# A change to a kernel

A Trainium2 kernel in raw Bass. Each change is traced through the code before it is run; then its result is given, and at the end why.

## The inputs

From the reference program:

~~~python
kernel_name = 'mk_decoder_preln_d1_seqx_r8_259a26'
~~~

The reference program's inputs, by name, type and shape:

~~~text
x: float32 [32, 64, 256]
ctx_2048: float32 [32, 64, 256]
L0_attn_Wq: float32 [256, 256]
L0_attn_Wk: float32 [256, 256]
L0_attn_Wv: float32 [256, 256]
L0_attn_Wo: float32 [256, 256]
L0_xattn_Wq: float32 [256, 256]
L0_xattn_bq: float32 [256]
L0_xattn_Wkv: float32 [256, 512]
L0_xattn_bkv: float32 [512]
L0_xattn_Wp: float32 [256, 256]
L0_xattn_bp: float32 [256]
L0_ffn_gate: float32 [8, 256]
L0_ffn_expert_bias: float32 [8]
L0_ffn_w1: float32 [8, 128, 256]
L0_ffn_w2: float32 [8, 256, 128]
L0_ffn_w3: float32 [8, 128, 256]
L0_ffn_shared_w1: float32 [128, 256]
L0_ffn_shared_w2: float32 [256, 128]
L0_ffn_shared_w3: float32 [128, 256]
~~~

## The kernel

This version passes the check below. Parts that the changes do not touch are left out, as marked.

~~~python
from contextlib import ExitStack
import numpy as np
import concourse.bass as bass
from concourse import mybir
F32 = mybir.dt.float32
BF16 = mybir.dt.bfloat16
F16 = mybir.dt.float16
U16 = mybir.dt.uint16
I32 = mybir.dt.int32
ALU = mybir.AluOpType
ACT = mybir.ActivationFunctionType
AX = mybir.AxisListType
P = 128
D = 256
C = D // P
# ... lines 16 to 18 left out
E = 8
EG = 4
F = 128
# ... lines 22 to 25 left out
HALF = NTOK // 2
RING = 4
# ... lines 28 to 34 stand in the diff
LN255 = float(np.log(255.0))
MAGIC = 1.5 * 2.0 ** 23
FLOOR = 1e-8
MARK = 3e38
UNIT = 2.0 ** -24
class Tile:
    def __init__(self, idx):
        self.idx, self.par = idx, idx % 2
# ... lines 43 to 46 left out
    def exists(self):
        return 0 <= self.idx < T
    def count(self, n, extra=0):
        return self.idx * n + extra
    def due(self, n, extra=0):
        return self.idx * n + extra if self.idx * n + extra > 0 else None
# ... lines 53 to 73 left out
def layer_kernel(nc, a):
    with ExitStack() as ctx:
        def sb(name, shape, dt=F32):
            return ctx.enter_context(nc.sbuf_tensor(name, shape, dt))
        def sem(name):
            return ctx.enter_context(nc.semaphore(name))
        ident = sb("ident", [P, P])
        ident_bf = sb("ident_bf", [P, P], BF16)
        ident_f16 = sb("ident_f16", [P, P], F16)
        rope_cos = sb("rope_cos", [P, HD])
# ... lines 84 to 90 stand in the diff
        b_xq = sb("b_xq", [1, D])
# ... lines 92 to 97 left out
        w_gate = sb("w_gate", [P, C, E])
        b_expert = sb("b_expert", [P, E])
        w_s1 = sb("w_s1", [P, C, F])
        w_s3 = sb("w_s3", [P, C, F])
# ... lines 102 to 128 left out
        x_in = sb("x_in", [P, 2, D])
        x_one = sb("x_one", [P, 2, D])
        x_two = sb("x_two", [P, D])
        x_out = sb("x_out", [P, D])
        stats = sb("stats", [P, 3, 6])
        mean_var = sb("mean_var", [P, 3, 2])
        var_eps = sb("var_eps", [P, 3])
        rstd = sb("rstd", [P, 3])
        shift = sb("shift", [P, 3])
        normed = sb("normed", [P, 3, D])
        normed_t = sb("normed_t", [P, 3, C, P])
# ... lines 140 to 156 left out
        sum_wide = sb("sum_wide", [P, D])
# ... lines 158 to 171 stand in the diff
        shared_h = sb("shared_h", [F, P])
        tanh = early[:, 0:2 * D].rearrange("p (e q) -> p e q", e=EG)
        expert_h = early[:, 2 * D:4 * D].bitcast(BF16).rearrange("p (e q) -> p e q", e=E)
# ... lines 175 to 178 left out
        def own_bank(t):
            return bank[5 if t.idx < 2 else 7]
# ... lines 181 to 186 left out
        ps_score = ctx.enter_context(nc.psum_tensor("ps_score", [P, 2, 2, KEYS], F32))
        ps_pv = ctx.enter_context(nc.psum_tensor("ps_pv", [P, 512], F32))
        bank = {n: ctx.enter_context(nc.psum_tensor(f"ps_{n}", [P, 512], F32)) for n in (5, 6, 7)}
# ... lines 190 to 196 left out
        w_loaded = sem("w_loaded")
# ... lines 198 to 227 left out
        ln_shifted = [sem(f"ln_shifted{i}") for i in range(3)]
        ln_scaled = [sem(f"ln_scaled{i}") for i in range(3)]
        ln_done = [sem(f"ln_done{i}") for i in range(3)]
        ln_turned = [sem(f"ln_turned{i}") for i in range(3)]
        ln_kept = [sem(f"ln_kept{i}") for i in range(3)]
        qkv_made = sem("qkv_made")
# ... lines 234 to 245 left out
        one_done = sem("one_done")
# ... lines 247 to 252 left out
        sum_spread = sem("sum_spread")
# ... lines 254 to 257 left out
        two_done = sem("two_done")
        gate_made = sem("gate_made")
# ... lines 260 to 269 stand in the diff
        hidden_tanhed = sem("hidden_tanhed")
# ... lines 271 to 274 left out
        settled = sem("settled")
        def over(ap, n):
            return ap.unsqueeze(2).to_broadcast([P, ap.shape[1], n])
        block = ctx.enter_context(nc.Block())
        @block.sync
        def _(sp):
            def load_x(t):
                if (due := (t + -1).due(1)) is not None:
                    sp.wait_ge(one_done, due)
                    sp.sem_inc(settled, 1)
                sp.dma_start(x_in[:, t.par, :], a["x"][bass.ds(t.idx, 1)].rearrange("o p d -> (o p) d")
                             ).then_inc(x_loaded[t.par], 16)
            load_x(Tile(0))
            for buf, name in ((ident, "ident"), (w_qkv, "w_qkv"), (rope_cos, "rope_cos"), (rope_sin, "rope_sin")):
                sp.dma_start(buf[:], a[name]).then_inc(qkv_loaded, 16)
            for buf, name in ((w_kv, "w_kv"), (b_k, "b_k"), (b_v, "b_v")):
                sp.dma_start(buf[:], a[name]).then_inc(kv_loaded, 16)
            for q in range(T // 4):
# ... lines 293 to 299 stand in the diff
            for n, name in enumerate(("w_1", "w_3", "w_2")):
                if n > 0:
                    sp.wait_ge(stage_cast, n)
                sp.dma_start(w_stage, a[name]).then_inc(stage_loaded, 16)
            def store(t):
                sp.wait_ge(out_done, t.count(1, 1))
                sp.sem_inc(settled, 1)
                sp.dma_start(a["out"][bass.ds(t.idx, 1)].rearrange("o p d -> (o p) d"), x_out[:]
                             ).then_inc(stored, 16)
            def turn(h, t):
                n = t.count(H, h)
                sp.wait_ge(prob_ready, n + 1)
                sp.sem_inc(settled, 1)
                if n == 0:
                    sp.wait_ge(v_turned, T // 4)
                    sp.sem_inc(settled, 1)
                if n == 2:
                    sp.wait_ge(stage_cast, 3)
                    sp.sem_inc(settled, 1)
                if (due := t.due(H, h - KEPT + 1)) is not None:
# ... lines 320 to 332 stand in the diff
            sp.wait_ge(stored, 16 * T)
        @block.gpsimd
        def _(pool):
# ... lines 336 to 338 left out
            pool.wait_ge(const_made, 2)
# ... lines 340 to 346 stand in the diff
                    ).then_inc(ln_scaled[kind], 1)
                pool.wait_ge(ln_scaled[kind], t.count(2, 1))
                pool.sem_inc(settled, 1)
                pool.tensor_tensor(rstd[:, kind:kind + 1], var_eps[:, kind:kind + 1], minus_half[:],
# ... lines 351 to 370 stand in the diff
                pool.tensor_tensor(hs[:], hs[:], over(hs_max[:], H), ALU.subtract).then_inc(hs_shift, 1)
            def norm_ho(t):
# ... lines 373 to 379 left out
                pool.tensor_tensor(ho_n[:], ho[:], over(hs_inv[:], HD), ALU.mult).then_inc(ho_done, 1)
            def spread_sums(t):
# ... lines 382 to 386 left out
                for c in range(C):
# ... lines 388 to 448 stand in the diff
                if (due := t.due(8)) is not None:
# ... lines 450 to 452 left out
                sn = rope_sin[:].rearrange("p (i j) -> p i j", j=2).unsqueeze(1).to_broadcast([P, 2 * H, HD // 2, 2])
                for j in range(2):
                    pool.tensor_tensor(out[:, :, :, j], sw[:, :, :, 1 - j], sn[:, :, :, j], ALU.mult
                        ).then_inc(rope_done, 1)
                pool.tensor_tensor(qk_rot[:], qk[:], rope_cos[:].unsqueeze(1).to_broadcast([P, 2 * H, HD]),
                                   ALU.mult).then_inc(rope_done, 1)
                pool.wait_ge(rope_done, t.count(4, 3))
                pool.sem_inc(settled, 1)
                pool.tensor_tensor(qk_rot[:], qk_rot[:], qk_sin[:], ALU.add).then_inc(rope_done, 1)
            def multiply(i, t, a_, b_):
# ... lines 463 to 465 left out
                pool.tensor_tensor(product[:, i % 2], a_, b_, ALU.mult).then_inc(multiplied, 1)
# ... lines 467 to 498 left out
            def body(t):
# ... lines 500 to 522 left out
                if a.exists():
# ... lines 524 to 528 left out
                    score_products(2, a)
# ... lines 530 to 548 stand in the diff
                    fold(G, a)
# ... lines 550 to 594 left out
        def _(act):
# ... lines 596 to 639 left out
            def ln_apply(kind, t):
                act.wait_ge(ln_shifted[kind], t.count(1, 1))
                if kind > 0:
                    act.wait_ge((one_done, two_done)[kind - 1], t.count(1, 1))
                if (due := t.due(1)) is not None:
                    act.wait_ge(ln_turned[kind], due)
                x = (x_in[:, t.par, :], x_one[:, t.par, :], x_two[:])[kind]
                act.activation(normed[:, kind, :], x, ACT.Identity, bias=shift[:, kind:kind + 1],
                               scale=rstd[:, kind:kind + 1]).then_inc(ln_done[kind], 1)
            def ln_keep(kind, t):
# ... lines 650 to 658 stand in the diff
                if i == 0:
                    if (due := t.due(4)) is not None:
                        act.wait_ge(rope_done, due)
                    act.copy(qk[:].rearrange("p h d -> p (h d)"), bank[6][:, :]).then_inc(qkv_kept, 1)
                else:
                    if (due := t.due(8)) is not None:
                        act.wait_ge(multiplied, due)
                    act.copy(v_tok[:].rearrange("p d h -> p h d"), heads(own_bank(t)[:, 0:D])).then_inc(qkv_kept, 1)
            def head_exp(t):
# ... lines 668 to 672 left out
                act.activation(hs_exp[:], hs[:], ACT.Exp, scale=HD ** -0.5).then_inc(hs_exped, 1)
# ... lines 674 to 715 left out
            def keep_xo(t):
# ... lines 717 to 719 left out
                act.copy(xo_raw[:].rearrange("p c q -> p (c q)"), ps_pv[:, 0:D]).then_inc(xo_kept, 1)
            def keep_one(t):
# ... lines 722 to 724 left out
                act.copy(x_one[:, t.par, :], one_bank(t)[:, 0:D]).then_inc(one_done, 1)
            def keep_two(t):
                act.wait_ge(ln_stat[2], t.count(2, 1))
                if (due := t.due(1)) is not None:
                    act.wait_ge(out_done, due)
# ... lines 730 to 736 stand in the diff
                act.wait_ge(shared_made, t.count(1, 1))
# ... lines 738 to 749 stand in the diff
                    act.wait_ge(hidden_chain, due)
                act.activation(tanh[:].rearrange("p e q -> p (e q)"), bank[(5, 7)[i]][:, :], ACT.Tanh, scale=0.5
                               ).then_inc(hidden_tanhed, 1)
            def body(t):
                a, n, m, o = t + 2, t + 1, t + -1, t + -2
# ... lines 755 to 762 stand in the diff
                        head_exp(n)
                    if h >= TURN and t.exists() and not by_dma(h - TURN):
# ... lines 765 to 776 stand in the diff
                        gate_tanhs(m)
                    if a.exists() and h == 6:
                        keep_qkv(1, a)
                    if a.exists() and h == 4 + behind:
# ... lines 781 to 783 left out
                    if n.exists() and h == 7 + late:
# ... lines 785 to 790 stand in the diff
                        shared_tanhs(m)
                    if t.exists():
# ... lines 793 to 805 stand in the diff
            act.wait_ge(kv_loaded, 16 * 3)
# ... lines 807 to 813 stand in the diff
                if u == 7:
                    keep_qkv(0, second)
                    keep_qkv(1, second)
# ... lines 817 to 824 stand in the diff
            keep_values(2)
# ... lines 826 to 828 left out
        def _(dve):
            def quantise_keys(u):
# ... lines 831 to 841 left out
                dve.tensor_tensor(kp, kp, over(k_inv[:], HD), ALU.mult).then_inc(k_chain, 1)
# ... lines 843 to 854 left out
            def low_part_of_keys(u):
# ... lines 856 to 858 left out
                dve.tensor_tensor(k_parts[:, r, :, :, 2, :].rearrange("p a h d -> p (a h) d"), kp,
                                  k_parts[:, r, :, :, 1, :].rearrange("p a h d -> p (a h) d"),
                                  ALU.subtract).then_inc(k_split, 1)
# ... lines 862 to 873 left out
            def value_maxima(c):
                dve.wait_ge(vt_kept, T // 4 * (c + 1))
# ... lines 876 to 882 stand in the diff
                dve.reciprocal(v_inv[:], v_scale[:]).then_inc(v_chain, 1)
                dve.wait_ge(v_chain, 4)
                for c in range(C):
                    dve.tensor_scalar(v_t[:, c, :], v_t[:, c, :], v_inv[:, c:c + 1], MAGIC, ALU.mult, ALU.add
                                      ).then_inc(v_chain, 1)
            def round_values():
                for c in range(C):
                    dve.wait_ge(v_chain, 5 + c)
                    dve.tensor_scalar(v_tq[:, c, :], v_t[:, c, :], MAGIC, None, ALU.subtract).then_inc(v_chain, 1)
# ... lines 892 to 980 left out
            def cross_sum(t):
# ... lines 982 to 984 left out
                dve.reciprocal(sum_inv[:], prob_sum[:, t.par, :]).then_inc(sum_inverted, 1)
            def cross_norm(t):
                dve.wait_ge(sum_turned, t.count(1, 1))
                dve.wait_ge(xo_kept, t.count(1, 1))
                if (due := t.due(1)) is not None:
# ... lines 990 to 1019 stand in the diff
                dve.wait_ge(chain, t.count(n, at + 1))
                dve.scalar_tensor_tensor(out=out, in0=th, scalar=0.5, in1=second, op0=ALU.mult, op1=ALU.mult
                                         ).then_inc(chain, 1)
            def shared_hidden(t):
# ... lines 1024 to 1026 left out
                silu_mul(t, shared_chain, 2, 0, shared_h[:], shared_tanh[:], bank[7][:, 0:P],
                         bank[7][:, P:2 * P])
            def expert_hidden(i, t):
                dve.wait_ge(hidden_tanhed, t.count(2, i + 1))
                dve.wait_ge(hidden_made, t.count(4, 2 * i + 2))
# ... lines 1032 to 1043 left out
            def loaded(t):
                dve.wait_ge(x_loaded[t.par], t.pairs(16, 16))
            def body(t):
                a, n, m, o = t + 2, t + 1, t + -1, t + -2
                late = 2 if t.starts() else 0
                behind = late // 2
                for h in range(H):
# ... lines 1051 to 1058 left out
                    if n.exists() and h == 13 + late:
                        largest_query(n)
# ... lines 1061 to 1067 stand in the diff
                    if n.exists() and not t.starts() and h == 6:
                        reduce_values(1, n)
# ... lines 1070 to 1092 left out
                    if a.exists() and h == 0:
                        loaded(a)
                        ln_gather(0, x_in[:, a.par, :], a)
                    if m.exists() and h == 11:
                        shared_hidden(m)
                    if n.exists() and h == 8 + late:
# ... lines 1099 to 1114 stand in the diff
            first, second = Tile(0), Tile(1)
            loaded(first)
            ln_gather(0, x_in[:, 0, :], first)
            ln_combine(0, first)
            dve.memset(routed_both[:].bitcast(F32), 0.0).then_inc(rows_set, 1)
# ... lines 1120 to 1153 left out
        def _(pe):
            def product_chunks(out, lhs, rhs, start=True, stop=True):
                for c in range(C):
                    mm = pe.matmul(out, lhs[c], rhs[c], start=start and c == 0, stop=stop and c == C - 1)
                return mm
            def turn_two(out, src):
                for c in range(C):
                    mm = pe.transpose(out[:, P * c:P * c + P], src[:, P * c:P * c + P], ident[:])
                return mm
            pe.wait_ge(qkv_loaded, 16 * 4)
            def key_product(u):
                if u - 2 > 0:
                    pe.wait_ge(k_split, u - 2)
                for i in range(2):
# ... lines 1168 to 1171 left out
                    mm = pe.matmul(o, ones_row[:], b_k[:], start=False, stop=True)
# ... lines 1173 to 1180 left out
            def turn_keys(t):
# ... lines 1182 to 1185 left out
                for j in range(H // 2):
                    mm = pe.transpose(ps_pv[:, :].bitcast(BF16)[:, P * j:P * j + P],
# ... lines 1188 to 1199 left out
            def turn_values(w):
# ... lines 1201 to 1204 left out
                for i in range(4):
                    for c in range(C):
                        t = 4 * w + i
                        mm = pe.transpose(out[:, D * i + P * c:D * i + P * c + P], v_tq[:, c, P * t:P * t + P],
# ... lines 1209 to 1218 left out
            def queries_or_keys(i, t):
                if (due := (t + -3).due(1)) is not None:
                    pe.wait_ge(out_done, due)
                if (due := t.due(2)) is not None:
                    pe.wait_ge(qkv_kept, due)
                pe.wait_ge(ln_kept[0], t.count(1, 1))
                mm = product_chunks(bank[6][:, D * i:D * i + D], [normed_t[:, 0, c, :] for c in range(C)],
                                    [w_qkv[:, c, D * i:D * i + D] for c in range(C)])
                if i == 1:
                    mm.then_inc(qkv_made, 1)
            def own_values(c, t):
                pe.wait_ge(ln_kept[0], t.count(1, 1))
                mm = pe.matmul(own_bank(t)[:, 0:D], normed_t[:, 0, c, :], w_qkv[:, c, 2 * D:3 * D], start=c == 0,
# ... lines 1232 to 1254 left out
            def q_turn(t):
                pe.wait_ge(q_chain, t.count(5, 5))
                for j in range(H // 2):
                    mm = pe.transpose(bank_bf[5][:, P * j:P * j + P],
# ... lines 1259 to 1267 left out
            def scores(h, i, t):
# ... lines 1269 to 1272 left out
                for b in range(2):
                    k0 = HALF * i + KEYS * b
                    mm = pe.matmul(ps_score[:, score_slot(n, i), b, :], queries[:, t.par, h // 2, h % 2, :],
                                   keys[:, h // 2, k0:k0 + KEYS], start=True, stop=True)
                mm.then_inc(score_made, 1)
            def turn(h, t):
# ... lines 1279 to 1282 left out
                for i in range(T):
                    mm = pe.transpose(out[:, P * i:P * i + P], prob[:, h % RING, P * i:P * i + P], ident_f16[:])
                mm.then_inc(turn_made, 1)
            def times_values(h, t):
# ... lines 1287 to 1297 left out
                for i in range(T):
                    for j in range(G):
                        mm = pe.matmul(out[j], beside_zeros(values, i, h + j), prob_t[:, t.count(H, h + j) % KEPT, i, :],
                                       start=(i == 0 and first), stop=(i == T - 1 and last))
                        if i == T - 1:
                            mm.then_inc(pv_done, 1)
            def sum_turn(t):
                pe.wait_ge(sum_spread, t.count(2, 2))
                for c in range(C):
                    mm = pe.transpose(bank[5][:, P * c:P * c + P], sum_wide[:, P * c:P * c + P], ident[:])
                mm.then_inc(sum_turned, 1)
            def xo_project(t):
# ... lines 1310 to 1314 left out
                pe.wait_ge(one_done, t.count(1, 1))
                out = bank[6][:, 0:D]
# ... lines 1317 to 1319 left out
            def gate_and_shared(i, t):
                xt = [normed_t[:, 2, c, :] for c in range(C)]
                if i == 0:
                    pe.wait_ge(ln_kept[2], t.count(1, 1))
                    product_chunks(bank[5][:, 0:E], xt, [w_gate[:, c, :] for c in range(C)]).then_inc(gate_made, 1)
                    if (t + 2).exists():
                        pe.wait_ge(one_done, (t + 2).count(1, 1))
# ... lines 1327 to 1347 stand in the diff
                    if (t + 2).exists():
                        pe.wait_ge(q_kept, (t + 2).count(2, 2))
                if i == 1 and j == 1:
                    pe.wait_ge(hidden_chain, t.count(4, 2))
                w = (w_1, w_3)[j]
                for e in range(EG):
                    mm = product_chunks(bank[b][:, P * e:P * e + P], [w[:, EG * i + e, c, :] for c in range(C)],
                                        [routed_t[:, EG * i + e, c, :] for c in range(C)])
                mm.then_inc(hidden_made, 1)
            def experts_out(t):
                pe.wait_ge(shared_chain, t.count(2, 2))
# ... lines 1359 to 1361 left out
                for e in range(E):
                    if e == EG:
                        pe.wait_ge(hidden_chain, t.count(4, 4))
                    mm = pe.matmul(out, expert_h[:, e, :], w_2[:, e, :], start=False, stop=(e == E - 1))
                mm.then_inc(moe_made, 1)
            def body(t):
                a, n, m, o = t + 2, t + 1, t + -1, t + -2
                late = 2 if t.starts() else 0
                behind = late // 2
                for h in range(H):
# ... lines 1372 to 1380 stand in the diff
                    if n.exists() and h == 12 + late:
                        ln_turn(1, n)
                    if m.exists() and h == 4:
# ... lines 1384 to 1390 stand in the diff
                    if n.exists() and h == 8 + late:
# ... lines 1392 to 1404 left out
                    if n.exists() and h == 13 + late:
                        q_turn(n)
                    if m.exists() and h == 10:
# ... lines 1408 to 1425 stand in the diff
                        times_values(0, t)
                    if n.exists() and h == 8 + late:
                        ho_project(n)
                    if h >= TURN and t.exists() and not by_dma(h - TURN):
                        turn(h - TURN, t)
                    if h < TURN and m.exists() and not by_dma(h - TURN):
# ... lines 1432 to 1439 stand in the diff
            ln_turn(0, first)
            queries_or_keys(0, first)
            queries_or_keys(1, first)
# ... lines 1443 to 1447 left out
            for u in range(T // 2 + 2):
# ... lines 1449 to 1455 stand in the diff
                    ln_turn(1, first)
# ... lines 1457 to 1460 left out
                if u == 6:
                    queries_or_keys(0, second)
                    queries_or_keys(1, second)
# ... lines 1464 to 1471 left out
def kernel(x, ctx_2048, L0_attn_Wq, L0_attn_Wk, L0_attn_Wv, L0_attn_Wo, L0_xattn_Wq, L0_xattn_bq,
# ... lines 1473 to 1488 left out
    arrays = {
# ... lines 1490 to 1500 left out
        "w_gate": chunked(np.asarray(L0_ffn_gate).T),
        "b_expert": np.broadcast_to(np.asarray(L0_ffn_expert_bias).reshape(1, E), (P, E)),
        "w_1": experts_in(L0_ffn_w1),
        "w_3": experts_in(L0_ffn_w3),
        "w_2": np.asarray(L0_ffn_w2).transpose(2, 0, 1),
        "w_s1": chunked(np.asarray(L0_ffn_shared_w1).T),
        "w_s3": chunked(np.asarray(L0_ffn_shared_w3).T),
        "w_s2": np.asarray(L0_ffn_shared_w2).T,
# ... lines 1509 to 1515 stand in the diff
    aps = {n: nc.dram_tensor(f"in_{n}", v.shape, F32, kind="ExternalInput").ap() for n, v in arrays.items()}
# ... lines 1517 to 1520 left out
~~~

## The check

Each version is built for the chip and then run in the instruction-level simulator with its race detector on. The run must end, and the outputs must be finite and agree with the reference within bounds. A version can fail by a data race, a semaphore race, a deadlock, NaN or inf, wrong values, a read of memory that it has not written, or a refusal by the build. The simulator fills memory that was never written with NaN and refuses most reads of bytes that still belong to an earlier tile.

## Change 1, to the kernel above

~~~diff
--- before.py
+++ after.py
@@ -28,7 +28,6 @@
 KEPT = 6
 LAG = 6
 TURN = 2
-POOL_NORMS = (0, 1, 2)
 BY_DMA = tuple(range(H))
 EPS = 1e-5
 FOLDED = (1, 2, 5, 6, 9, 10, 13, 14)
@@ -84,7 +83,6 @@
         rope_sin = sb("rope_sin", [P, HD])
         ones_row = sb("ones_row", [1, P])
         minus_half = sb("minus_half", [P, 1])
-        earlier = sb("earlier", [P, E, E])
         w_qkv = sb("w_qkv", [P, C, 3 * D])
         w_o = sb("w_o", [P, C, D])
         w_xq = sb("w_xq", [P, C, D])
@@ -158,14 +156,10 @@
         xo_raw = sb("xo_raw", [P, C, P])
         xo_t = sb("xo_t", [P, C, P])
         gate_tanh = sb("gate_tanh", [P, E])
-        gate = sb("gate", [P, 3, E])
-        ahead = sb("ahead", [P, E, E])
-        beats = sb("beats", [P, E, E])
-        ties = sb("ties", [P, E, E])
+        gate = sb("gate", [P, 4, E])
         routed_gate = sb("routed_gate", [P, E])
-        last_gate = sb("last_gate", [P, 4, E])
         routed_both = sb("routed_both", [P, 2, E * D], BF16)
-        gate_wide = routed_both[:, 0, :].bitcast(F32).rearrange("p (e q) -> p e q", e=E)
+        routed_tok = routed_both[:, 0, :].rearrange("p (e d) -> p e d", e=E)
         routed_t = routed_both[:, 1, :].rearrange("p (e c q) -> p e c q", e=E, c=C)
         k_parts = routed_both[:].rearrange("p r (a h b d) -> p r a h b d", a=2, h=H, b=4)
         shared_tanh = sb("shared_tanh", [F, P])
@@ -260,10 +254,8 @@
         shared_made = sem("shared_made")
         gate_tanhed = sem("gate_tanhed")
         gate_chain = sem("gate_chain")
-        last_chain = sem("last_chain")
-        gate_spread = sem("gate_spread")
-        gate_kept = sem("gate_kept")
-        routed_kept = sem("routed_kept")
+        routed_made = sem("routed_made")
+        routed_turned = sem("routed_turned")
         shared_tanhed = sem("shared_tanhed")
         shared_chain = sem("shared_chain")
         hidden_made = sem("hidden_made")
@@ -293,7 +285,7 @@
                 sp.dma_start(cond_t[:, :, KEYS * q:KEYS * q + KEYS], a["cond_t"][q]).then_inc(cond_loaded[q], 16)
             for buf, name in ((w_o, "w_o"), (w_xq, "w_xq"), (b_xq, "b_xq"), (w_p, "w_p"),
                               (b_p, "b_p"), (w_gate, "w_gate"), (b_expert, "b_expert"),
-                              (earlier, "earlier"), (w_s1, "w_s1"), (w_s3, "w_s3"),
+                              (w_s1, "w_s1"), (w_s3, "w_s3"),
                               (w_s2, "w_s2")):
                 sp.dma_start(buf[:], a[name]).then_inc(w_loaded, 16)
             load_x(Tile(1))
@@ -320,13 +312,23 @@
                     sp.wait_ge(pv_done, due)
                     sp.sem_inc(settled, 1)
                 sp.dma_start_transpose(prob_t[:, n % KEPT], prob[:, h % RING, :]).then_inc(prob_turned[n % KEPT], 16)
+            def turn_routed(t):
+                sp.wait_ge(routed_made, t.count(E, E))
+                sp.sem_inc(settled, 1)
+                if (due := t.due(4)) is not None:
+                    sp.wait_ge(hidden_made, due)
+                    sp.sem_inc(settled, 1)
+                sp.dma_start_transpose(routed_t.rearrange("p e c q -> p (e c) q"),
+                                       routed_tok.rearrange("p e d -> p (e d)")).then_inc(routed_turned, 16)
             def body(t):
                 for h in range(H):
+                    if (t + -1).exists() and h == 13:
+                        turn_routed(t + -1)
                     if t.exists() and by_dma(h):
                         turn(h, t)
                     if h == 9 and (t + 3).exists():
                         load_x(t + 3)
-                    if h == 4 and (t + -2).exists():
+                    if h == 5 and (t + -2).exists():
                         store(t + -2)
             load_x(Tile(2))
             over_tiles(body)
@@ -340,7 +342,7 @@
             def ln_scale(kind, t):
                 pool.wait_ge(ln_stat[kind], t.count(2, 2))
                 pool.sem_inc(settled, 1)
-                if kind not in POOL_NORMS and (due := t.due(1)) is not None:
+                if (due := t.due(1)) is not None:
                     pool.wait_ge(ln_done[kind], due)
                     pool.sem_inc(settled, 1)
                 pool.tensor_scalar(var_eps[:, kind:kind + 1], mean_var[:, kind, 1:2], EPS, None, ALU.add
@@ -351,20 +353,9 @@
                                    ALU.pow).then_inc(ln_scaled[kind], 1)
                 pool.wait_ge(ln_scaled[kind], t.count(2, 2))
                 pool.sem_inc(settled, 1)
-                if kind not in POOL_NORMS:
-                    pool.tensor_scalar(shift[:, kind:kind + 1], mean_var[:, kind, 0:1],
-                                       rstd[:, kind:kind + 1], -1.0, ALU.mult, ALU.mult
-                        ).then_inc(ln_shifted[kind], 1)
-                    return
-                if kind > 0:
-                    pool.wait_ge((one_done, two_done)[kind - 1], t.count(1, 1))
-                    pool.sem_inc(settled, 1)
-                if (due := t.due(1)) is not None:
-                    pool.wait_ge(ln_turned[kind], due)
-                    pool.sem_inc(settled, 1)
-                x = (x_in[:, t.par, :], x_one[:, t.par, :], x_two[:])[kind]
-                pool.tensor_scalar(normed[:, kind, :], x, mean_var[:, kind, 0:1], rstd[:, kind:kind + 1],
-                                   ALU.subtract, ALU.mult).then_inc(ln_done[kind], 1)
+                pool.tensor_scalar(shift[:, kind:kind + 1], mean_var[:, kind, 0:1],
+                                   rstd[:, kind:kind + 1], -1.0, ALU.mult, ALU.mult
+                    ).then_inc(ln_shifted[kind], 1)
             def shift_scores(t):
                 pool.wait_ge(hs_shift, t.count(2, 1))
                 pool.sem_inc(settled, 1)
@@ -388,61 +379,6 @@
                     of = sum_inv[:, 2 * G * c:2 * G * c + 2 * G].rearrange("p (j g) -> p g j", j=2)
                     pool.tensor_copy(sum_wide[:, P * c:P * c + P].rearrange("p (g j d) -> p g j d", g=G, j=2),
                                      of.unsqueeze(3).to_broadcast([P, G, 2, HD])).then_inc(sum_spread, 1)
-            def choose(t):
-                pool.wait_ge(gate_tanhed, t.count(1, 1))
-                pool.sem_inc(settled, 1)
-                if (due := t.due(2)) is not None:
-                    pool.wait_ge(gate_spread, due)
-                    pool.sem_inc(settled, 1)
-                sig, biased, rank = gate[:, 0, :], gate[:, 1, :], gate[:, 2, :]
-                mine = biased.unsqueeze(2).to_broadcast([P, E, E])
-                others = biased.unsqueeze(1).to_broadcast([P, E, E])
-                pool.tensor_scalar(sig, gate_tanh[:], 0.5, 0.5, ALU.mult, ALU.add).then_inc(gate_chain, 1)
-                pool.wait_ge(gate_chain, t.count(12, 1))
-                pool.sem_inc(settled, 1)
-                pool.tensor_tensor(biased, sig, b_expert[:], ALU.add).then_inc(gate_chain, 1)
-                pool.wait_ge(gate_chain, t.count(12, 2))
-                pool.sem_inc(settled, 1)
-                pool.tensor_tensor(ahead[:], others, mine, ALU.subtract).then_inc(gate_chain, 1)
-                pool.wait_ge(gate_chain, t.count(12, 3))
-                pool.sem_inc(settled, 1)
-                pool.tensor_scalar(ties[:], ahead[:], 0.0, None, ALU.is_equal).then_inc(gate_chain, 1)
-                pool.tensor_scalar(beats[:], ahead[:], 0.0, None, ALU.is_gt).then_inc(gate_chain, 1)
-                pool.wait_ge(gate_chain, t.count(12, 5))
-                pool.sem_inc(settled, 1)
-                pool.tensor_tensor(ties[:], ties[:], earlier[:], ALU.mult).then_inc(gate_chain, 1)
-                pool.wait_ge(gate_chain, t.count(12, 6))
-                pool.sem_inc(settled, 1)
-                pool.tensor_tensor(beats[:], beats[:], ties[:], ALU.add).then_inc(gate_chain, 1)
-                pool.wait_ge(gate_chain, t.count(12, 7))
-                pool.sem_inc(settled, 1)
-                pool.tensor_tensor(ties[:, :, 0:4], beats[:, :, 0:4], beats[:, :, 4:8], ALU.add
-                    ).then_inc(gate_chain, 1)
-                pool.wait_ge(gate_chain, t.count(12, 8))
-                pool.sem_inc(settled, 1)
-                pool.tensor_tensor(ties[:, :, 4:6], ties[:, :, 0:2], ties[:, :, 2:4], ALU.add
-                    ).then_inc(gate_chain, 1)
-                pool.wait_ge(gate_chain, t.count(12, 9))
-                pool.sem_inc(settled, 1)
-                pool.tensor_tensor(rank, ties[:, :, 4], ties[:, :, 5], ALU.add).then_inc(gate_chain, 1)
-                pool.wait_ge(gate_chain, t.count(12, 10))
-                pool.sem_inc(settled, 1)
-                pool.tensor_scalar(rank, rank, 2.0, None, ALU.is_lt).then_inc(gate_chain, 1)
-                pool.wait_ge(gate_chain, t.count(12, 11))
-                pool.sem_inc(settled, 1)
-                pool.tensor_tensor(routed_gate[:], rank, sig, ALU.mult).then_inc(gate_chain, 1)
-            def route(i, t):
-                pool.wait_ge(gate_kept, t.count(2, i + 1))
-                pool.sem_inc(settled, 1)
-                pool.wait_ge(ln_kept[2], t.count(1, 1))
-                pool.sem_inc(settled, 1)
-                if (due := t.due(4)) is not None:
-                    pool.wait_ge(hidden_made, due)
-                    pool.sem_inc(settled, 1)
-                pool.tensor_tensor(routed_t[:, EG * i:EG * i + EG],
-                                   normed_t[:, 2].unsqueeze(1).to_broadcast([P, EG, C, P]),
-                                   gate_wide[:, EG * i:EG * i + EG, :].unsqueeze(2).to_broadcast([P, EG, C, P]),
-                                   ALU.mult).then_inc(routed_kept, 1)
             def rope(t):
                 pool.wait_ge(qkv_kept, t.count(2, 1))
                 pool.sem_inc(settled, 1)
@@ -530,19 +466,13 @@
                     score_products(3, a)
                 if n.exists():
                     ln_scale(1, n)
-                if m.exists() and t.exists():
-                    choose(m)
                 if a.exists():
                     fold(2, a)
                     fold(3, a)
                     fold_more(2, a)
                     fold_more(3, a)
-                if m.exists() and t.exists():
-                    route(0, m)
                 if a.exists():
                     shift_scores(a)
-                if m.exists() and t.exists():
-                    route(1, m)
                 if a.exists():
                     value_products(0, a)
                     value_products(1, a)
@@ -650,9 +580,6 @@
                 act.wait_ge(ln_turned[kind], t.count(1, 1))
                 if (due := t.due((2, 1, 1)[kind])) is not None:
                     act.wait_ge((qkv_made, xq_made, shared_made)[kind], due)
-                if kind == 2:
-                    if (due := t.due(2)) is not None:
-                        act.wait_ge(routed_kept, due)
                 act.copy(normed_t[:, kind].rearrange("p c q -> p (c q)"), bank[5][:, 0:D]).then_inc(ln_kept[kind], 1)
             def keep_qkv(i, t):
                 act.wait_ge(qkv_made, t.count(2, i + 1))
@@ -730,7 +657,7 @@
                 act.copy(x_two[:], bank[6][:, 0:D]).then_inc(two_done, 1)
             def gate_tanhs(t):
                 act.wait_ge(gate_made, t.count(1, 1))
-                if (due := t.due(12, -11)) is not None:
+                if (due := t.due(6, -5)) is not None:
                     act.wait_ge(gate_chain, due)
                 act.activation(gate_tanh[:], bank[5][:, 0:E], ACT.Tanh, scale=0.5).then_inc(gate_tanhed, 1)
             def shared_tanhs(t):
@@ -738,12 +665,13 @@
                 if (due := t.due(2)) is not None:
                     act.wait_ge(shared_chain, due)
                 act.activation(shared_tanh[:], bank[7][:, 0:P], ACT.Tanh, scale=0.5).then_inc(shared_tanhed, 1)
-            def keep_gates(i, t):
-                act.wait_ge(gate_spread, t.count(2, i + 1))
-                if (due := t.due(2)) is not None:
-                    act.wait_ge(routed_kept, due)
-                act.copy(gate_wide[:, EG * i:EG * i + EG, :].rearrange("p e q -> p (e q)"), bank[6 + i][:, :]
-                         ).then_inc(gate_kept, 1)
+            def route(e, t):
+                if e == 0:
+                    act.wait_ge(gate_chain, t.count(6, 6))
+                    if (due := t.due(16)) is not None:
+                        act.wait_ge(routed_turned, due)
+                act.activation(routed_tok[:, e, :], normed[:, 2, :], ACT.Copy, scale=routed_gate[:, e:e + 1]
+                               ).then_inc(routed_made, 1)
             def hidden_tanh(i, t):
                 act.wait_ge(hidden_made, t.count(4, 2 * i + 1))
                 if (due := t.due(4, 2 * i)) is not None:
@@ -755,8 +683,8 @@
                 late = 2 if t.starts() else 0
                 behind = late // 2
                 for h in range(H):
-                    if o.exists() and h == 0:
-                        hidden_tanh(1, o)
+                    if o.exists() and h in (1, 2):
+                        hidden_tanh(h - 1, o)
                     if n.exists() and h == 13 + late:
                         keep_queries(n)
                     if t.starts() and h == 2:
@@ -765,12 +693,15 @@
                         keep_turned(h - TURN, t)
                     if h < TURN and m.exists() and not by_dma(h - TURN):
                         keep_turned(H + h - TURN, m)
-                    if m.exists() and t.exists() and h == 13:
-                        keep_gates(1, m)
-                    if m.exists() and h == 14:
-                        hidden_tanh(0, m)
+                    if m.exists() and h in (12, 13):
+                        for e in range(EG * (h - 12), EG * (h - 12) + EG):
+                            route(e, m)
                     if m.exists() and h == 6:
                         keep_two(m)
+                    if m.exists() and h == 8:
+                        ln_apply(2, m)
+                    if n.exists() and h == 10 + late:
+                        ln_apply(1, n)
                     if m.exists() and h == 9:
                         ln_keep(2, m)
                     if m.exists() and h == 10:
@@ -785,6 +716,8 @@
                         keep_ho(n)
                     if n.exists() and h == 11 + late:
                         ln_keep(1, n)
+                    if a.exists() and h == 1 + behind:
+                        ln_apply(0, a)
                     if a.exists() and h == 2 + behind:
                         ln_keep(0, a)
                     if m.exists() and h == 10:
@@ -793,13 +726,10 @@
                         exp_head(h, t)
                     if m.exists() and h == 1:
                         keep_xo(m)
-                    if m.exists() and t.exists() and h == 12:
-                        keep_gates(0, m)
                     if n.exists() and h == 7 + late:
                         keep_one(n)
             first, second = Tile(0), Tile(1)
-            if 0 not in POOL_NORMS:
-                ln_apply(0, first)
+            ln_apply(0, first)
             ln_keep(0, first)
             keep_qkv(0, first)
             keep_qkv(1, first)
@@ -807,7 +737,7 @@
             for u in range(T // 2 + 2):
                 if u == 5:
                     head_exp(first)
-                if u == 5 and 0 not in POOL_NORMS:
+                if u == 5:
                     ln_apply(0, second)
                 if u == 6:
                     ln_keep(0, second)
@@ -817,8 +747,7 @@
                 if u == 8:
                     keep_ho(first)
                 if u == 9:
-                    if 1 not in POOL_NORMS:
-                        ln_apply(1, first)
+                    ln_apply(1, first)
                     ln_keep(1, first)
                 keys_and_values(u)
             keep_queries(first)
@@ -876,7 +805,7 @@
                 dve.tensor_reduce(v_max[:, c:c + 1], v_t[:, c, :], AX.X, ALU.max, apply_absolute_value=True
                                   ).then_inc(v_chain, 1)
             def scale_values():
-                dve.wait_ge(w_loaded, 16 * 11)
+                dve.wait_ge(w_loaded, 16 * 10)
                 dve.wait_ge(v_chain, 2)
                 dve.tensor_scalar(v_scale[:], v_max[:], 1.0 / 127.0, FLOOR, ALU.mult, ALU.max).then_inc(v_chain, 1)
                 dve.wait_ge(v_chain, 3)
@@ -990,30 +919,24 @@
                     dve.wait_ge(xo_projected, due)
                 dve.tensor_tensor(xo_t[:].rearrange("p c q -> p (c q)"), bank[5][:, 0:D],
                                   xo_raw[:].rearrange("p c q -> p (c q)"), ALU.mult).then_inc(xo_done, 1)
-            def choose_last(t):
-                sig, biased, marked, best = (last_gate[:, i, :] for i in range(4))
+            def choose(t):
+                sig, biased, marked, best = (gate[:, i, :] for i in range(4))
                 dve.wait_ge(gate_tanhed, t.count(1, 1))
-                dve.tensor_scalar(sig, gate_tanh[:], 0.5, 0.5, ALU.mult, ALU.add).then_inc(last_chain, 1)
-                dve.wait_ge(last_chain, 1)
+                dve.tensor_scalar(sig, gate_tanh[:], 0.5, 0.5, ALU.mult, ALU.add).then_inc(gate_chain, 1)
+                dve.wait_ge(gate_chain, t.count(6, 1))
                 dve.scalar_tensor_tensor(out=biased, in0=sig, scalar=1.0, in1=b_expert[:], op0=ALU.mult, op1=ALU.add
-                                         ).then_inc(last_chain, 1)
-                dve.wait_ge(last_chain, 2)
-                dve.max(best, biased).then_inc(last_chain, 1)
-                dve.wait_ge(last_chain, 3)
-                dve.memset(best[:, 2:8], -MARK).then_inc(last_chain, 1)
-                dve.wait_ge(last_chain, 4)
-                dve.match_replace(marked, best, biased, MARK).then_inc(last_chain, 1)
-                dve.wait_ge(last_chain, 5)
-                dve.wait_ge(gate_spread, t.count(2))
+                                         ).then_inc(gate_chain, 1)
+                dve.wait_ge(gate_chain, t.count(6, 2))
+                dve.max(best, biased).then_inc(gate_chain, 1)
+                dve.wait_ge(gate_chain, t.count(6, 3))
+                dve.memset(best[:, 2:8], -MARK).then_inc(gate_chain, 1)
+                dve.wait_ge(gate_chain, t.count(6, 4))
+                dve.match_replace(marked, best, biased, MARK).then_inc(gate_chain, 1)
+                dve.wait_ge(gate_chain, t.count(6, 5))
+                if (due := t.due(E)) is not None:
+                    dve.wait_ge(routed_made, due)
                 dve.scalar_tensor_tensor(out=routed_gate[:], in0=marked, scalar=MARK, in1=sig, op0=ALU.is_equal,
-                                         op1=ALU.mult).then_inc(last_chain, 1)
-            def route_last(i, t):
-                dve.wait_ge(gate_spread, t.count(2, i + 1))
-                dve.wait_ge(ln_kept[2], t.count(1, 1))
-                dve.wait_ge(hidden_made, t.count(4))
-                dve.tensor_tensor(routed_t[:, EG * i:EG * i + EG], normed_t[:, 2].unsqueeze(1).to_broadcast([P, EG, C, P]),
-                                  bank[6 + i][:, :].rearrange("p (e q) -> p e q", e=EG).unsqueeze(2).to_broadcast([P, EG, C, P]),
-                                  ALU.mult).then_inc(routed_kept, 1)
+                                         op1=ALU.mult).then_inc(gate_chain, 1)
             def silu_mul(t, chain, n, at, out, th, first_, second):
                 dve.scalar_tensor_tensor(out=th, in0=th, scalar=1.0, in1=first_, op0=ALU.add, op1=ALU.mult
                                          ).then_inc(chain, 1)
@@ -1061,7 +984,7 @@
                         quantise_queries(n)
                     if n.exists() and not t.starts() and h == 6:
                         sum_scores(n)
-                    if o.exists() and h == 0:
+                    if o.exists() and h == 1:
                         expert_hidden(0, o)
                     if n.exists() and not t.starts() and h == 6:
                         invert_sums(n)
@@ -1099,16 +1022,11 @@
                         dve.wait_ge(ho_projected, n.count(1, 1))
                         ln_gather(1, one_bank(n)[:, 0:D], n)
                         ln_combine(1, n)
-                    if o.exists() and h == 1:
+                    if o.exists() and h == 2:
                         expert_hidden(1, o)
-                    if m.exists() and not t.exists() and h == 14:
-                        route_last(1, m)
-                    if m.exists() and not t.exists():
-                        if h == 10:
-                            choose_last(m)
-                        if h == 13:
-                            route_last(0, m)
-                    if o.exists() and h == 2:
+                    if m.exists() and h == 10:
+                        choose(m)
+                    if o.exists() and h == 3:
                         add_out(o)
                     if t.exists():
                         bias(h, t)
@@ -1327,21 +1245,13 @@
                     product_chunks(bank[7][:, 0:P], [w_s1[:, c, :] for c in range(C)], xt)
                 else:
                     product_chunks(bank[7][:, P:2 * P], [w_s3[:, c, :] for c in range(C)], xt).then_inc(shared_made, 1)
-            def spread_gates(i, t):
-                if (t + 1).exists():
-                    pe.wait_ge(gate_chain, t.count(12, 12))
-                else:
-                    pe.wait_ge(last_chain, 6)
-                pe.wait_ge(two_done, t.count(1, 1))
-                if i == 1:
-                    pe.wait_ge(shared_chain, t.count(2, 2))
-                for e in range(EG):
-                    mm = pe.matmul(bank[6 + i][:, P * e:P * e + P], routed_gate[:, EG * i + e:EG * i + e + 1]
-                                   .to_broadcast([P, P]), ident[:], start=True, stop=True)
-                mm.then_inc(gate_spread, 1)
             def experts(i, j, t):
                 b = ((5, 6), (7, 5))[i][j]
-                pe.wait_ge(routed_kept, t.count(2, i + 1))
+                pe.wait_ge(routed_turned, t.count(16, 16))
+                if i == 1 and j == 0:
+                    pe.wait_ge(shared_chain, t.count(2, 2))
+                if i == 0 and j == 1:
+                    pe.wait_ge(two_done, t.count(1, 1))
                 if i == 0 and j == 0:
                     if t.starts():
                         pe.wait_ge(stage_cast, 3)
@@ -1372,9 +1282,8 @@
                     if t.starts() and h == 0:
                         pe.wait_ge(keys_ready, T)
                         pe.wait_ge(values_half, 2)
-                    if m.exists() and h == 14:
-                        spread_gates(1, m)
                     if o.exists() and h == 0:
+                        experts(0, 0, o)
                         experts(0, 1, o)
                     if t.exists():
                         scores(h, 0, t)
@@ -1384,7 +1293,7 @@
                         sum_turn(m)
                     if a.exists() and h == 5:
                         own_values(0, a)
-                    if o.exists() and h == 2:
+                    if o.exists() and h == 3:
                         experts_out(o)
                     if t.exists() and h == 11:
                         times_values(G, t)
@@ -1408,18 +1317,15 @@
                         gate_and_shared(0, m)
                     if o.exists() and h == 0:
                         experts(1, 0, o)
-                    if o.exists() and h == 1:
+                    if o.exists() and h == 2:
                         experts(1, 1, o)
                     if n.exists() and h == 12 + late:
                         xq(n)
                     if m.exists() and h == 2:
                         times_values(3 * G, m)
-                    if m.exists() and h == 13:
-                        spread_gates(0, m)
                     if a.exists() and h == 4 + behind:
+                        queries_or_keys(0, a)
                         queries_or_keys(1, a)
-                    if a.exists() and h == 3 + behind:
-                        queries_or_keys(0, a)
                     if t.exists() and h == 7:
                         if t.starts():
                             pe.wait_ge(zeros_set, 1)
@@ -1432,8 +1338,6 @@
                         turn(H + h - TURN, m)
                     if m.exists() and h == 10:
                         gate_and_shared(1, m)
-                    if m.exists() and h == 14:
-                        experts(0, 0, m)
                     if a.exists() and h == 6:
                         own_values(1, a)
             first, second = Tile(0), Tile(1)
@@ -1449,7 +1353,7 @@
                 if u < T // 4:
                     pe.wait_ge(cond_loaded[u], 16)
                 if u == 8:
-                    pe.wait_ge(w_loaded, 16 * 11)
+                    pe.wait_ge(w_loaded, 16 * 10)
                     ho_turn(first)
                     ho_project(first)
                 if u == 9:
@@ -1509,7 +1413,6 @@
         "rope_cos": cos,
         "rope_sin": sin,
         "ident": np.eye(P, dtype=np.float32),
-        "earlier": np.broadcast_to(np.tril(np.ones((E, E), np.float32), -1), (P, E, E)),
     }
     arrays = {n: np.ascontiguousarray(v) for n, v in arrays.items()}
     nc = bacc.Bacc("TRN2", target_bir_lowering=False, num_devices=1, dynamic_dma_scratch_size=8192)
~~~

### Trace

1. Hunks in diff order.
   - `POOL_NORMS`, `earlier`, `ahead`, `beats`, `ties` and `last_gate` go. `gate` becomes [P, 4, E].
   - `gate_wide` becomes bf16 `routed_tok`, half 0 of `routed_both`.
   - Semaphores `last_chain`, `gate_spread`, `gate_kept` and `routed_kept` go. `routed_made` and `routed_turned` come.
   - SP loses one load, gains `turn_routed` at h 13, and moves `store` from h 4 to h 5.
   - Pool `ln_scale` always makes `shift`. Pool `choose` and `route` go.
   - ACT gains `route` at h 12 and 13 and `ln_apply` at h 1, 8 and 10. `hidden_tanh` moves to h 1 and 2.
   - DVE runs `choose` at h 10 for every tile. `expert_hidden` moves to h 1 and 2, `add_out` to h 3.
   - PE loses `spread_gates`. Experts (0,0), (0,1) and (1,0) run at h 0, (1,1) at h 2, `experts_out` at h 3, both `queries_or_keys` at h 4.
   - Two `w_loaded` waits become `16 * 10`.

2. Load count. The remaining loads are w_o, w_xq, b_xq, w_p, b_p, w_gate, b_expert, w_s1, w_s3 and w_s2, which is ten. 160 is exact at both printed waits.

3. Does the transpose have the right layout? The source is [128, 2048] bf16 and the destination is viewed as [128, 16, 128], like the `prob` transposes. Block i holds columns 128i to 128i+127. With i = 2e + c this is `routed_t[:, e, c, :]`, features on partitions. The dtype is 2-byte, the destination is SBUF, and the issuer is SP. The Trainium skill's DMA page requires transposes to be issued on HWDGE and forbids two transposing streams at once. All printed transposes are on SP, so this is one stream.

4. `routed_turned` increments. Tile 0 gives 16, tile 1 gives 32. Can two be in flight and fill each other's count? `route(0, t)` waits `routed_turned` >= 16·t before writing tile t, and SP waits `routed_made` >= 8(t+1). The transposes are therefore strictly serial, and full multiples of 16 are awaited.

5. Reuse of `routed_tok`, `routed_t` and `routed_gate`.
   - ACT overwrites `routed_tok` only after the previous transpose lands.
   - SP waits `hidden_made` >= 4·t, so all four expert products of tile t-1 have read `routed_t`.
   - DVE waits `routed_made` >= 8·t before rewriting `routed_gate`.
   - The alias `k_parts` belongs to the prelude. Its PE reads precede `gate_made` in PE order, then come `gate_tanhed`, `gate_chain` 6 and the first route. The chain closes it.

6. `choose` by numbers. Six increments per tile, waits at 6t+1 to 6t+5, and ACT `route` at 6t+6. `gate_tanhs` waits 6t-5, which is op 1 of tile t-1, the only reader of `gate_tanh`. For tile 0 `due` gives None. Slices 0 to 3 of `gate` are disjoint. Top two are kept, slots 2 to 7 become -MARK, and `match_replace` marks the two. This is the arithmetic that the last tile used before.

7. Values of `route`. normed times gate, rounded once to bf16, then transposed. Before, the transposed fp32 value was multiplied and rounded once. The function is the same. The per-partition `scale` pointer is a form that ScalarE takes. fp32 in SBUF to bf16 in SBUF is legal.

8. RAW on `normed[:, 2]` within ACT: `ln_done[2]`, PE turn, `ln_turned`, `ln_kept`, `gate_made`, `gate_chain` 6. The line `act.wait_ge(gate_chain, t.count(6, 6))` closes it, given that the hidden `ln_turn` waits `ln_done`. For the WAR at the next tile, `expert_hidden(0, t)` on DVE comes after `routed_made`, and before the next `ln_gather(2)`.

9. `shift`, `rstd` and `var_eps`. Pool waits `ln_done[kind]` >= t before touching them for tile t, and ACT waits `ln_shifted` >= t+1. In the prelude ACT runs `ln_apply(0, first)`, `ln_apply(0, second)` at u 5, and `ln_apply(1, first)` at u 9. The last one waits `one_done` >= 1, yet no printed prelude line calls `keep_one(first)`. Is that a self-deadlock? The old Pool waited for the same 1 before `ln_done[1]`, and the old ACT `ln_keep(1, first)` followed at the same u. The increment must precede it in the hidden lines, so this resolves.

10. Removed waits. `ln_keep(2)` no longer waits `routed_kept`. The readers of `normed_t[2]` are now only the PE gate and shared products, covered by `shared_made`. `mean_var` is read by Pool before `ln_shifted`, hence before `ln_done`.

11. Middle trip t = 5: m = 4, o = 3.
    - PE h 0: experts(0,0,3) waits `routed_turned` >= 64, issued by SP at t = 4, h 13. It also waits `q_kept` for tile 5, so bank 5 is free.
    - (0,1) writes bank 6 after `two_done` >= 4.
    - (1,0) writes bank 7 after `shared_chain` >= 8.
    - ACT h 1 reads bank 5 and DVE reads banks 5 and 6.
    - PE h 2: (1,1) rewrites bank 5 after `hidden_chain` >= 14. ACT h 2 reads bank 7, DVE reads banks 7 and 5.
    - `experts_out(3)` at h 3 waits `hidden_chain` >= 16, before `sum_turn(4)` at h 4 on bank 5 and `own_values` at h 5 on bank 7.
    - `queries_or_keys(0, 7)` at h 4 waits `out_done` >= 4, which is `add_out(3)` at DVE h 3. SP stores at h 5.

12. Does `ln_turn(0, a)` on bank 5 collide with (1,1), now one head later? Its call and its waits are left out. ACT takes it at h 2, and PE `queries_or_keys` uses it at h 4. If it stood at h 2 before (1,1) and waited for the hidden chain, PE would block. The printed lines cannot settle this.

13. Cycle test around h 10 to 13.
    - `ln_apply(2, m)` at h 8 follows `keep_two` at h 6. `ln_keep` at h 9 precedes gate at h 10.
    - DVE `choose` at h 10 needs ACT and PE only up to h 10.
    - `ln_apply(1, n)` at h 10 needs DVE h 8 and Pool `ln_scale(1, n)`, which stands before any Pool step printed as later work.
    - SP at h 13 needs ACT `route` at h 13, which runs ahead of `exp_head(13)`. ACT there needs PE h 13 at most. The prob ring needs only turns of earlier heads, already issued.

    No cycle appears.

14. Last trips. At t = T, SP `turn_routed(T-1)` and ACT `route` run without t existing. At t = T+1 the experts, `add_out` and `store` finish. No condition excludes the last tile.

15. Weighing. No fault follows from the printed lines. The riskiest new access is the SP transpose reading `routed_tok` and writing `routed_t`, closed by `sp.wait_ge(routed_made, t.count(E, E))` and the `hidden_made` wait. The remaining doubt is the unseen `ln_turn(0, a)` and the tighter ACT waits, which would give a deadlock. The forecast is a pass.

Verdict before the run: it passes the check (chance of passing: 73 in 100).

### Result

The version failed with a data race.

~~~text
PsumBankConflict: PSUM bank conflict (core 0): PE WRITE(ps_5) and the earlier Activation READ(ps_5) both use PSUM bank 5, partitions 0-31, and nothing orders them: the earlier instruction is Activation instruction #92 and engine PE is only synchronized with Activation instructions through #89.
Prior Instruction I-4182 : ACT TensorCopy wait:S[qkv_made]>=6 out=[dt.float32@normed_t_set:[[768, 128], [1, 256]]] in=[dt.float32@ps_5_set:[[512, 128], [1, 256]]]  update:S[ln_kept0]++1
Current Instruction I-10351 :  PE Matmult wait:S[sum_spread]>=2 out=[dt.float32@ps_5_set:[[512, 128], [1, 128]]] in=[dt.float32@ident_set:[[128, 128], [1, 128]], dt.float32@sum_wide_set:[[256, 128], [1, 128]]] start_tensor_calc=True stop_tensor_calc=True is_transpose=True tile_size=(128, 128) tile_position=(0, 0) 
~~~

## Trying a fix

The message has ACT `ln_keep` reading bank 5 and PE `sum_turn` overwriting it. `qkv_made` >= 6 is `t.due(2)` of tile 3; `sum_spread` >= 2 is tile 0. Both belong to trip t = 1, where a = 3 and m = 0. ACT copies at h 2, PE transposes at h 4, and `sum_spread` says nothing about that copy. The old `queries_or_keys(0, a)` at h 3 waited `ln_kept[0]` >= 4 and so ordered PE first. The change moved this call to h 4, where the body places it after `sum_turn(m)`. A repair can give PE that `ln_kept[0]` count before `sum_turn` writes. Putting it in `sum_turn` keeps the projections together at h 4. The printed gate product already waits `ln_kept[2]` before rewriting bank 5.

~~~diff
--- before.py
+++ after.py
@@ -1221,4 +1221,6 @@
                             mm.then_inc(pv_done, 1)
             def sum_turn(t):
+                if (t + 3).exists():
+                    pe.wait_ge(ln_kept[0], (t + 3).count(1, 1))
                 pe.wait_ge(sum_spread, t.count(2, 2))
                 for c in range(C):
~~~

For tile 0 the new wait is `ln_kept[0]` >= 4, the increment of the very read named. PE waits for the same count later in h 4, so a new cycle is unlikely, and no space is added. Without an a tile there is no such read. The main risk is a hidden second fault from t = 2: the left-out `ln_turn(0, a)` also uses bank 5 and may stand at h 2, before `experts(1, 1, o)`. Chance of passing: 66 in 100.

The patched version passed the check.

The run confirms that the added wait orders PE behind ACT's copy; the patched version was not run on a chip. It cures the fault and keeps every part of the change. PE can no longer start `sum_turn` while ACT's `ln_keep` for the tile three ahead is unfinished. The forecast's second fault rested on the left-out place of `ln_turn(0, a)`; none appeared.

## Why change 1 failed

The deciding rule is in the message and on the Trainium skill's PSUM page: two engines that use one bank and quadrant must be ordered. The count `sum_spread` >= 2 carries no news of this ACT read. Before the change, the wait inside an earlier call on PE's queue protected `sum_turn`, which had none of its own for that read.

A chip could be harmed: an overlap raises `PSUM_COLLISION` with wrong read data, and a transpose that came first would overwrite the values that `normed_t` needs (not run).

The trace in hindsight. Step 12 missed the fault. It says "ACT takes it at h 2, and PE `queries_or_keys` uses it at h 4" but asked only about `ln_turn(0, a)` and a deadlock. It never placed `sum_turn(m)`, a bank 5 write also at h 4, between them.

Step 11 did visit that write ("before `sum_turn(4)` at h 4 on bank 5") but checked it only against the expert products, not against `ln_keep(0, 7)`. The positions "h 2" and "h 4" alone give no order between ACT and PE, since heads are only issue positions on separate queues. `queries_or_keys` is ordered behind the copy by its own wait on `ln_kept[0]`; `sum_turn` had no such wait.

Step 10 listed removed waits but not this moved one. Step 15's "No fault follows from the printed lines" is therefore false. Its remaining doubt, a deadlock, was not what happened, and the patched version ran to its end with `ln_turn(0, a)` untouched.

To carry over. When a call is moved later on an engine's queue, list the waits inside it and every instruction that it used to precede and now follows. Any of those that uses a PSUM bank, or bytes, that another engine also uses may have relied on the moved wait.
